# A change to a kernel

A Trainium2 kernel in Tile for eight cores. Each change is traced through the code before it is run; then its result is given, and at the end why.

## The inputs

From the reference program:

~~~python
kernel_name = 'mk_prb_d2_jaxref_r8_9c1601'
~~~

The reference program's inputs, by name, type and shape, before any split over the cores:

~~~text
L0_attn_hidden_states: bfloat16 [2, 1024, 256]
L0_attn_q_w: bfloat16 [256, 256]
L0_attn_q_b: bfloat16 [256]
L0_attn_k_w: bfloat16 [256, 256]
L0_attn_k_b: bfloat16 [256]
L0_attn_v_w: bfloat16 [256, 256]
L0_attn_v_b: bfloat16 [256]
L0_attn_o_w: bfloat16 [256, 256]
L0_attn_o_b: bfloat16 [256]
L0_ffn_W_up: bfloat16 [1024, 256]
L0_ffn_W_gate: bfloat16 [1024, 256]
L0_ffn_W_down: bfloat16 [256, 1024]
L1_attn_q_w: bfloat16 [256, 256]
L1_attn_k_w: bfloat16 [256, 256]
L1_attn_v_w: bfloat16 [256, 256]
L1_attn_q_b: bfloat16 [256]
L1_attn_k_b: bfloat16 [256]
L1_attn_v_b: bfloat16 [256]
L1_attn_out_w: bfloat16 [256, 256]
L1_attn_out_b: bfloat16 [256]
L1_ffn_SU_ug: bfloat16 [256]
L1_ffn_SU_dp: bfloat16 [1024]
L1_ffn_Wscale_ug: bfloat16 [2048]
L1_ffn_Wscale_dp: bfloat16 [256]
L1_ffn_W_up: bfloat16 [1024, 256]
L1_ffn_W_gate: bfloat16 [1024, 256]
L1_ffn_W_down: bfloat16 [256, 1024]
~~~

## The kernel

This version passes the check below. Lines that stand in the diff are not repeated here, as marked.

~~~python
import ml_dtypes
import numpy as np
from concourse import mybir
import concourse.bass as bass
AF = mybir.ActivationFunctionType
OP = mybir.AluOpType
AX = mybir.AxisListType
BF = mybir.dt.bfloat16
F32 = mybir.dt.float32
ALL = ("core_a", "core_b", "hbm")
GROUPS = [list(range(8))]
def input_shard_spec():
    spec = {"L0_attn_hidden_states": ("core_a", ("core_b", "hbm"), None)}
    for n in ("L0_attn_q_w", "L0_attn_k_w", "L0_attn_v_w", "L0_attn_o_w",
              "L1_attn_q_w", "L1_attn_k_w", "L1_attn_v_w", "L1_attn_out_w",
              "L0_ffn_W_up", "L0_ffn_W_gate",
              "L1_ffn_W_up", "L1_ffn_W_gate", "L1_ffn_W_down"):
        spec[n] = (ALL, None)
    spec["L0_ffn_W_down"] = (None, ALL)
    spec["L1_ffn_Wscale_dp"] = (ALL,)
    return spec
def _hadamard(n):
    h = np.ones((1, 1), np.float32)
    while h.shape[0] < n:
        h = np.block([[h, h], [h, -h]])
    return h.astype(np.float32)
def kernel(tc, ins, outs):
    nc = tc.nc
    V, S, G, PE, SP = nc.vector, nc.scalar, nc.gpsimd, nc.tensor, nc.sync
    out = outs[0]
    of = out[:, :, :].flatten_outer_dims()
    p = np.arange(128)
    h128 = _hadamard(128)
# ... lines 34 to 40 stand in the diff
    rope = np.zeros((128, 4, 2, 256), np.float32)
    rope[:, :, 0, :] = np.cos(ang).reshape(128, 4, 256)
    rope[:, :, 1, :] = (np.sin(ang) * sgn).reshape(128, 4, 256)
    rope_d = nc.inline_tensor(rope.transpose(1, 0, 2, 3).copy(), name="rope_tab")
    ET = mybir.EngineType
    with tc.sbuf_pool(name="sb", bufs=1) as sb, \
            tc.manual_schedule(engines={ET.PE, ET.Activation, ET.DVE, ET.Pool, ET.SP}):
        def T(shape, dt, name):
            return sb.tile(shape, dt, name=name)
        def mm(o, l, r, first, last=False):
            PE.matmul(o, lhsT=l, rhs=r, start=first, stop=last, skip_group_check=True)
        def fl(ap):
            return ap.rearrange("p a b -> p (a b)")
# ... lines 54 to 67 stand in the diff
        SP.dma_start(out=u0[:, 2, :].rearrange("p (t e) -> p t e", t=2),
                     in_=ins["L0_ffn_W_down"][:, :].rearrange("(t p) e -> p t e", p=128))
        ca = T([128, 256], BF, "ca")
        SP.dma_start(out=ca[:], in_=cst_a[:, :])
        wn0 = T([128, 256], BF, "wn0")
        x = T([128, 2, 256], BF, "x")
# ... lines 74 to 80 stand in the diff
        V.memset(rowb[:], 0.0)
        rows = {}
        for i, n in enumerate(("L0_attn_k_b", "L0_attn_v_b", "L0_attn_q_b", "L0_attn_o_b", "L1_attn_k_b",
                               "L1_attn_v_b", "L1_attn_q_b", "L1_attn_out_b")):
            rows[n] = rowb[:, i, :]
        def row_dma(n):
            SP.dma_start(out=rows[n][0:1, :], in_=ins[n][:].unsqueeze(0))
        wn1 = T([128, 256], BF, "wn1")
        for i, n in enumerate(("q", "k", "v", "out")):
            SP.dma_start(out=wn1[32 * i:32 * i + 32, :], in_=ins[f"L1_attn_{n}_w"][:, :])
        for n in ("L0_attn_k_b", "L0_attn_v_b", "L0_attn_q_b"):
            row_dma(n)
        u1 = T([128, 2, 256], BF, "u1")
        brA = T([12, 128], BF, "brA")
        SP.dma_start(out=cbm[:], in_=cst_b[:, :])
        SP.dma_start(out=brA[2:4, :], in_=ins["L1_ffn_SU_ug"][:].rearrange("(t p) -> t p", t=2))
        SP.dma_start(out=brA[4:12, :], in_=ins["L1_ffn_SU_dp"][:].rearrange("(t p) -> t p", t=8))
        SP.dma_start(out=u1[:, 0, :], in_=ins["L1_ffn_W_up"][:, :])
        SP.dma_start(out=u1[:, 1, :], in_=ins["L1_ffn_W_gate"][:, :])
        for n in ("L0_attn_o_b", "L1_attn_k_b", "L1_attn_q_b", "L1_attn_v_b"):
            row_dma(n)
        pid_sp = SP.partition_id()
        cs = T([128, 2, 256], F32, "cs")
        pos = SP.snap(pid_sp % 4)
        SP.dma_start(out=cs[:].unsqueeze(0).rearrange("a p b c -> p a b c"),
                     in_=rope_d[bass.ds(pos, 1), :, :, :].rearrange("a p b c -> p a b c"))
        d1 = T([32, 1024], BF, "d1")
        SP.dma_start(out=d1[:], in_=ins["L1_ffn_W_down"][:, :])
        dsc = T([32, 1], BF, "dsc")
        SP.dma_start(out=dsc[:], in_=ins["L1_ffn_Wscale_dp"][:].unsqueeze(1))
        row_dma("L1_attn_out_b")
        wrm = T([128, 512], BF, "wrm")
        V.memset(wrm[:], 0.0)
        ones = T([128, 256], BF, "ones")
        V.memset(ones[:], 0.0)
        V.memset(ones[0:1, :], 1.0)
        rsw = T([128, 2, 256], BF, "rsw")
        V.memset(rsw[:], 0.0)
        onesf = T([128, 128], F32, "onesf")
        V.memset(onesf[:], 1.0)
        pwr = T([128, 2], F32, "pwr")
        V.memset(pwr[:], -0.5)
        epsc = T([128, 1], F32, "epsc")
        V.memset(epsc[:], 1e-6)
        va = T([128, 2, 2, 130], BF, "va")
        V.memset(va[:, :, :, 128:130], 1.0)
        pid_v = V.partition_id()
        b4 = V.snap((pid_v // 4) * 4)
        dum = T([128, 1], F32, "dum")
        S.activation(dum[:], epsc[:], AF.Exp)
        psa = tc.psum_pool(name="psa", bufs=1)
        pa = psa.__enter__()
        nps = [0]
        def PS(bank, shape, dt, name):
            nps[0] += 1
            return pa.tile(shape, dt, name=name, tag=f"p{nps[0]}", bufs=1, offset=2048 * bank)
        def warm(n, cols=512, bank=7):
            w = PS(bank, [128, 512], F32, "w")
            for _ in range(n):
                mm(w[:, 0:cols], wrm[:, 0:128], wrm[:, 0:cols], True, True)
        asum = T([128, 3], F32, "asum")
        ajunk = T([128, 3, 256], BF, "ajunk")
        for i in range(3):
# ... lines 144 to 161 stand in the diff
            for t in range(2):
                V.tensor_scalar(xn[:, t, :], src[:, t, :], mv[:, t, 0:1], rs[:, t:t + 1], OP.subtract, OP.mult)
                for kt in range(2):
                    PE.transpose(pt[kt][:, t, :], xn[:, t, 128 * kt:128 * kt + 128], ident)
# ... lines 166 to 171 stand in the diff
            PE.transpose(pw0[:, kt, :], wn0[:, 128 * kt:128 * kt + 128], ident)
        wt0 = T([128, 256], BF, "wt0")
        S.copy(wt0[:], fl(pw0[:]))
# ... lines 175 to 181 stand in the diff
        tsum = T([128, 3], F32, "tsum")
        V.tensor_reduce(tsum[:], pas[:].rearrange("p (r c) -> p c r", c=3), AX.X, OP.add)
        scl = T([128, 3], F32, "scl")
        V.tensor_scalar(scl[:], tsum[:], 1.0 / 262144.0, 1e-8, OP.mult, OP.add)
        thr = T([128, 2, 3], F32, "thr")
        V.tensor_scalar(thr[:, 0, :], scl[:], 0.5, None, OP.mult)
        V.tensor_scalar(thr[:, 1, :], scl[:], -0.5, None, OP.mult)
# ... lines 189 to 226 stand in the diff
        ta = T([128, 4, 512], BF, "ta")
        gg = T([128, 4, 512], BF, "gg")
        def ffn0_mm(i, fp, bank):
            pf = PS(bank, [128, 2, 256], F32, "pf")
            for f in range(2):
                for kt in range(2):
                    mm(pf[:, f, :], e2[i][:, 2 * fp + f, kt, :], xt0[:, kt, :], kt == 0 and f == 0, kt == 1)
            return pf
        def ffn0_up(fp, bank):
            pf = ffn0_mm(0, fp, bank)
            S.activation(th[:, fp, :], fl(pf[:]), AF.Tanh, scale=hs0)
            V.scalar_tensor_tensor(ta[:, fp, :], th[:, fp, :], 1.0, fl(pf[:]), OP.add, OP.mult)
        def ffn0_gate(fp, bank, eng):
# ... lines 240 to 246 stand in the diff
        for t in range(2):
            mm(pk[t][:], ones[:, 0:128], rows["L0_attn_k_b"], True)
            for kt in range(2):
                mm(pk[t][:], xt0[:, kt, 128 * t:128 * t + 128], e0v[:, kt, 1, :], False, kt == 1)
            S.activation(mk[:, t, :], pk[t][:], AF.Relu, scale=-1.0)
            S.activation(mk[:, t, :], mk[:, t, :], AF.Exp, scale=-1.0)
            V.scalar_tensor_tensor(kp[:, t, :], pk[t][:], 0.0, mk[:, t, :], OP.max, OP.add)
        for t in range(2):
            mm(pv0[:, t, :], ones[:, 0:128], rows["L0_attn_v_b"], t == 0)
# ... lines 256 to 262 stand in the diff
                mm(pc[:, m, :], kp[:, t, 128 * m:128 * m + 128], va[:, t, m, :], m == 0 and t == 0, t == 1)
        kvm = T([128, 2, 128], F32, "kvm")
        V.tensor_tensor(kvm[:], pc[:, :, 0:128], mask.unsqueeze(1).to_broadcast([128, 2, 128]), OP.mult)
        kvs = T([128, 2, 17], F32, "kvs")
        V.tensor_copy(kvs[:, :, 16:17], pc[:, :, 128:129])
        V.tensor_reduce(kvs[:, :, 0:16], kvm[:].rearrange("p m (h e) -> p m e h", h=8), AX.X, OP.add)
# ... lines 269 to 288 stand in the diff
        cb = T([128, 12], F32, "cb")
        S.copy(cb[:], pcb[:])
        su_ug, su_dp = cb[:, 2:4], cb[:, 4:12]
# ... lines 292 to 347 stand in the diff
                mm(pu1[:, 2 * i + kt, :], u1[:, i, 128 * kt:128 * kt + 128], du[:, i, :], i == 0 and kt == 0, True)
# ... lines 349 to 362 stand in the diff
                mm(ph1[:, :, k2, :], nhad if (k2 == 1 and kt == 1) else had, utv[:, :, kt, :], k2 == 0 and kt == 0, kt == 1)
        wt3 = T([128, 2, 2, 128], BF, "wt3")
        for k2 in range(2):
            S.activation(wt3[:, :, k2, :], ph1[:, :, k2, :], AF.Copy, scale=su_ug[:, k2:k2 + 1])
# ... lines 367 to 375 stand in the diff
        ev = gat["ev"]
        def proj(pp, mi, n, m):
            bs = (rows[n], rsw[:, 1 - mi, :])
            for j, mm_ in enumerate((mi, mi + 4)):
                mm(pp[:, j, :], bs[j][:, 128 * m:128 * m + 128], ones[:, :], j == 0)
                for kt in range(2):
                    mm(pp[:, j, :], e1v[:, kt, mm_, 128 * m:128 * m + 128], xt1[:, kt, :], False, kt == 1)
        def ropes(dst, pp, m):
            ra = sb.tile([128, 2, 256], F32, name="ra", tag="ra", bufs=2)
            V.tensor_tensor(ra[:], pp[:], cs[:], OP.mult)
            V.tensor_tensor(dst[:, m, :], ra[:, 0, :], ra[:, 1, :], OP.add)
        qm = T([128, 2, 2, 2, 128], BF, "qm")
        def qmask(m):
            for e in range(2):
                V.tensor_scalar(qm[:, m, :, e, :], qT[:, m, :].rearrange("p (t c) -> p t c", t=2), par[:, e:e + 1], None, OP.mult)
        S.copy(x1[:], y0[:])
        pk0 = PS(0, [128, 2, 256], F32, "pk0")
        proj(pk0, 1, "L1_attn_k_b", 0)
        ropes(kT, pk0, 0)
        bcast("ek0", kT[:, 0, :])
        pv = PS(1, [128, 2, 256], F32, "pv")
        for t in range(2):
            mm(pv[:, t, :], ones[:, 0:128], rows["L1_attn_v_b"], t == 0)
            for kt in range(2):
                mm(pv[:, t, :], xt1[:, kt, 128 * t:128 * t + 128], e1v[:, kt, 2, :], False, kt == 1)
        vn = T([128, 2, 256], BF, "vn")
        S.copy(vn[:], pv[:])
        ev = gat["ev"]
        bcast("ev", fl(vn[:]))
        pq0 = PS(2, [128, 2, 256], F32, "pq0")
        proj(pq0, 0, "L1_attn_q_b", 0)
        ropes(qT, pq0, 0)
        qmask(0)
        h1 = T([128, 8, 256], BF, "h1")
        th1 = T([128, 8, 256], BF, "th1")
        gt1 = T([128, 8, 256], BF, "gt1")
        pgs = []
        def ffn1_gate(h, bank):
            pf = PS(bank, [128, 2, 256], F32, "pg")
            for f in range(2):
                for kt in range(2):
                    mm(pf[:, f, :], e3av[:, 2 * h + f, 1, kt, :], xt1[:, kt, :], kt == 0 and f == 0, kt == 1)
            S.activation(fl(th1[:, 2 * h:2 * h + 2, :]), fl(pf[:]), AF.Tanh, scale=0.5)
            pgs.append(pf)
        def ffn1_silu(h):
            V.scalar_tensor_tensor(fl(gt1[:, 2 * h:2 * h + 2, :]), fl(th1[:, 2 * h:2 * h + 2, :]), 1.0, fl(pgs[h][:]), OP.add, OP.mult)
        kb = [T([128, 4, 2, 128], BF, f"kb{m}") for m in range(2)]
        def kcopy(m):
            V.tensor_copy(kb[m][:].rearrange("p r t c -> p r (t c)"), ek[m][:, bass.ds(b4, 4), :])
        def vcopy():
            for t in range(2):
                V.tensor_copy(vb[:].rearrange("p (r t) h c -> p r t h c", t=2)[:, :, t, :, 0:16],
                              ev[:, bass.ds(b4, 4), 256 * t:256 * t + 256].rearrange("p r (h c) -> p r h c", h=16))
        ffn1_gate(0, 3)
        ffn1_gate(1, 6)
        ffn1_silu(0)
        kcopy(0)
        ffn1_silu(1)
        pk1 = PS(4, [128, 2, 256], F32, "pk1")
        proj(pk1, 1, "L1_attn_k_b", 1)
        ffn1_gate(2, 5)
        ffn1_gate(3, 7)
        ropes(kT, pk1, 1)
        bcast("ek1", kT[:, 1, :])
        y1 = None
        pus = [None] * 4
        def ffn1_up(f):
            h = f // 2
            if f % 2 == 0:
                pus[h] = PS(7, [128, 2, 256], F32, "pu")
            for kt in range(2):
# ... lines 447 to 468 stand in the diff
                dv = dst[:].rearrange("p (a b c) -> p a b c", b=2, c=32 * g)
                V.tensor_tensor(dv[:, :, 0, :], sv[:, :, 0, :], sv[:, :, 1, :], OP.add)
                V.tensor_tensor(dv[:, :, 1, :], sv[:, :, 0, :], sv[:, :, 1, :], OP.subtract)
                src, dst = dst, src
            wt4 = T([128, 8, 32], BF, "wt4")
            V.tensor_tensor(wt4[:], src[:].rearrange("p (t c) -> p t c", t=8),
                            su_dp.unsqueeze(2).to_broadcast([128, 8, 32]), OP.mult)
            bcast("e3b", fl(wt4[:]))
        e3b = gat["e3b"]
        e3bv = e3b[:].rearrange("p r (t c) -> p r t c", t=8)
        def ffn1_down(i):
            nonlocal y1
            if i == 0:
                y1 = PS(6, [128, 2, 256], F32, "y1")
                for t in range(2):
                    mm(y1[:, t, :], ones[:, 0:128], rows["L1_attn_out_b"], t == 0)
                return
            f = i - 1
            for t in range(2):
                mm(y1[:, t, :], h1[:, f, 128 * t:128 * t + 128], e3bv[:, :, f, :], False)
        pq1 = [None]
        def q1(j):
            if j == 0:
                pq1[0] = PS(7, [128, 2, 256], F32, "pq1")
            bs = (rows["L1_attn_q_b"], rsw[:, 1, :])
            mm(pq1[0][:, j, :], bs[j][:, 128:256], ones[:, :], j == 0)
            for kt in range(2):
                mm(pq1[0][:, j, :], e1v[:, kt, 4 * j, 128:256], xt1[:, kt, :], False, kt == 1)
            if j == 1:
# ... lines 498 to 591 stand in the diff
~~~

## The check

Each version is built for the chip and then run in the instruction-level simulator with its race detector on. The run must end, and the outputs must be finite and agree with the reference within bounds. A version can fail by a data race, a semaphore race, a deadlock, NaN or inf, wrong values, a read of memory that it has not written, or a refusal by the build. The simulator fills memory that was never written with NaN and refuses most reads of bytes that still belong to an earlier tile. Tile gives a tile its slot at its first write; tiles of one tag take their slots in the order in which the code first writes them, while other ready work may be reordered; a deadlock over slots is found when the kernel is built.

## Change 1, to the kernel above

~~~diff
--- before.py
+++ after.py
@@ -34,7 +34,12 @@
     eye = np.eye(128, dtype=np.float32)
     blk = (p[:, None] // 16 == p[None, :] // 16).astype(np.float32)
     cst_a = nc.inline_tensor(np.concatenate([eye, -eye], 1).astype(ml_dtypes.bfloat16), name="cst_a")
-    cst_b = nc.inline_tensor(np.concatenate([blk, h128, -h128], 1).astype(ml_dtypes.bfloat16), name="cst_b")
+    sel = np.zeros((128, 2, 128), np.float32)
+    for jp in range(2):
+        for c in range(4):
+            for d in range(16):
+                sel[16 * (4 * jp + c) + d, jp, 32 * c + d] = 1.0
+    cst_b = nc.inline_tensor(np.concatenate([blk, h128, -h128, sel.reshape(128, 256)], 1).astype(ml_dtypes.bfloat16), name="cst_b")
     inv = 1.0 / 10000.0 ** (np.arange(0, 16, 2, dtype=np.float32) / 16)
     ang = np.arange(1024, dtype=np.float32)[None, :] * inv[p % 8][:, None].astype(np.float32)
     sgn = np.where(p % 16 < 8, -1.0, 1.0)[:, None]
@@ -54,14 +59,15 @@
         gshape = {"easum": [128, 8, 3], "e0": [128, 8, 8, 32], "e2u": [128, 8, 256], "e2g": [128, 8, 256],
                   "ekv": [128, 8, 34], "e2b": [128, 8, 256], "e1": [128, 12, 8, 32], "e3a": [128, 8, 512], "ek0": [128, 8, 256],
                   "ev": [128, 8, 512], "ek1": [128, 8, 256], "e3b": [128, 8, 256], "fin0": [128, 8, 256],
-                  "fin1": [128, 8, 256]}
+                  "fin1": [128, 8, 256], "fin2": [128, 8, 256]}
         gat = {n: T(sh, F32 if n in ("easum", "ekv") else BF, n) for n, sh in gshape.items()}
         cctx = tc.collective(replica_groups=GROUPS, shared_outs=[t[:] for t in gat.values()], sems=len(gat))
         cc = cctx.__enter__()
         gsem = dict(zip(gat, cc.sems))
-        def bcast(n, src, pat="R p f -> S p R f"):
-            cc.remote_dma_broadcast_einops(gat[n][:], src, remote_sem=gsem[n], repeat=pat)
-            cc.wait_inc(gsem[n], 16, acquire=[gat[n][:]])
+        def bcast(n, src, pat="R p f -> S p R f", dst=None):
+            dst = gat[n][:] if dst is None else dst
+            cc.remote_dma_broadcast_einops(dst, src, remote_sem=gsem[n], repeat=pat)
+            cc.wait_inc(gsem[n], 16, acquire=[dst])
         u0 = T([128, 3, 256], BF, "u0")
         SP.dma_start(out=u0[:, 0, :], in_=ins["L0_ffn_W_up"][:, :])
         SP.dma_start(out=u0[:, 1, :], in_=ins["L0_ffn_W_gate"][:, :])
@@ -74,7 +80,7 @@
         SP.dma_start(out=x[:], in_=ins["L0_attn_hidden_states"][0, :, :].rearrange("(t p) d -> p t d", p=128))
         for i, n in enumerate(("q", "k", "v", "o")):
             (SP, SP, G, G)[i].dma_start(out=wn0[32 * i:32 * i + 32, :], in_=ins[f"L0_attn_{n}_w"][:, :])
-        cbm = T([128, 384], BF, "cbm")
+        cbm = T([128, 640], BF, "cbm")
         ident, nident = ca[:, 0:128], ca[:, 128:256]
         mask, had, nhad = cbm[:, 0:128], cbm[:, 128:256], cbm[:, 256:384]
         rowb = T([128, 8, 256], BF, "rowb")
@@ -144,18 +150,18 @@
             S.activation(ajunk[:, i, :], u0[:, i, :], AF.Abs, accum_out=asum[:, i:i + 1])
         easum = gat["easum"]
         bcast("easum", asum[:])
-        def ln_stats(src, tag):
-            mv = T([128, 2, 2], F32, f"mv{tag}")
-            ve = T([128, 2], F32, f"ve{tag}")
-            rs = T([128, 2], F32, f"rs{tag}")
-            for t in range(2):
-                st = T([128, 6], F32, f"st{tag}{t}")
-                V.bn_stats(out=st[:], in_=src[:, t, :])
-                V.bn_aggr(out=mv[:, t, :], in_=st[:])
-                V.tensor_scalar(ve[:, t:t + 1], mv[:, t, 1:2], 1e-5, None, OP.add)
-                G.tensor_tensor(rs[:, t:t + 1], ve[:, t:t + 1], pwr[:, 0:1], OP.pow)
-            return mv, rs
-        def ln_apply(src, mv, rs, tag):
+        ln = {}
+        def ln_stat(src, tag, t):
+            if t == 0:
+                ln[tag] = (T([128, 2, 2], F32, f"mv{tag}"), T([128, 2], F32, f"ve{tag}"), T([128, 2], F32, f"rs{tag}"))
+            mv, ve, rs = ln[tag]
+            st = T([128, 6], F32, f"st{tag}{t}")
+            V.bn_stats(out=st[:], in_=src[:, t, :])
+            V.bn_aggr(out=mv[:, t, :], in_=st[:])
+            V.tensor_scalar(ve[:, t:t + 1], mv[:, t, 1:2], 1e-5, None, OP.add)
+            G.tensor_tensor(rs[:, t:t + 1], ve[:, t:t + 1], pwr[:, 0:1], OP.pow)
+        def ln_apply(src, tag):
+            mv, _, rs = ln[tag]
             xn = T([128, 2, 256], BF, f"xn{tag}")
             xt = T([128, 2, 256], BF, f"xt{tag}")
             pt = [PS((3, 4)[kt], [128, 2, 128], BF, f"pt{tag}{kt}") for kt in range(2)]
@@ -166,6 +172,7 @@
             S.copy(xt[:, 0, :], fl(pt[0][:]))
             V.tensor_copy(xt[:, 1, :], fl(pt[1][:]))
             return xt
+        ln_stat(x, "0", 0)
         warm(8)
         pw0 = PS(0, [128, 2, 128], BF, "pw0")
         for kt in range(2):
@@ -175,7 +182,7 @@
         e0 = gat["e0"]
         bcast("e0", wt0[:].rearrange("p (a c) -> p a c", c=32), "R p a c -> S p a R c")
         e0v = e0[:].rearrange("p (k m) r c -> p k m (r c)", k=2)
-        mv0, rs0 = ln_stats(x, "0")
+        ln_stat(x, "0", 1)
         pas = PS(1, [128, 24], F32, "pas")
         mm(pas[:], onesf[:], fl(easum[:]), True, True)
         warm(5)
@@ -189,38 +196,31 @@
         hs0 = thr[:, 0, 0:1]
         tq = T([128, 3, 2, 256], BF, "tq")
         wt2 = T([128, 3, 256], BF, "wt2")
-        def quant(i, bank):
+        qps = {}
+        def quant_a(i, bank):
             V.tensor_scalar(tq[:, i, 0, :], u0[:, i, :], thr[:, 0, i:i + 1], None, OP.is_gt)
             V.tensor_scalar(tq[:, i, 1, :], u0[:, i, :], thr[:, 1, i:i + 1], None, OP.is_lt)
-            pw2 = PS(bank, [128, 2, 128], F32, "pw2")
+            pw2 = qps[i] = PS(bank, [128, 2, 128], F32, "pw2")
             for h in range(2):
                 mm(pw2[:, h, :], tq[:, i, 0, 128 * h:128 * h + 128], ident, h == 0)
                 mm(pw2[:, h, :], tq[:, i, 1, 128 * h:128 * h + 128], nident, False, True)
-            S.copy(wt2[:, i, :], fl(pw2[:]))
+        def quant_b(i):
+            S.copy(wt2[:, i, :], fl(qps[i][:]))
             bcast(("e2u", "e2g", "e2b")[i], wt2[:, i, :])
-        quant(0, 2)
-        xt0 = ln_apply(x, mv0, rs0, "0")
-        quant(1, 5)
-        quant(2, 1)
+        quant_a(0, 2)
+        quant_b(0)
+        xt0 = ln_apply(x, "0")
+        quant_a(1, 5)
+        quant_b(1)
+        quant_a(2, 6)
         vb = T([128, 8, 16, 32], BF, "vb")
-        G.memset(vb[:, :, :, 16:32], 0.0)
-        G.memset(vb[:, :, :, 16:17], 1.0)
+        V.memset(vb[:, :, :, 16:32], 0.0)
+        V.memset(vb[:, :, :, 16:17], 1.0)
+        e2 = [gat["e2u"][:].rearrange("p r (k c) -> p r k c", k=2), gat["e2g"][:].rearrange("p r (k c) -> p r k c", k=2)]
+        e2b = gat["e2b"]
         pid_g = G.partition_id()
         wsc = ins["L1_ffn_Wscale_ug"][:].rearrange("(a r p) -> a r p", a=2, r=8)
         G.dma_start(out=brA[0:2, :].unsqueeze(1), in_=wsc[:, bass.ds(pid_g, 1), :])
-        e2 = [gat["e2u"][:].rearrange("p r (k c) -> p r k c", k=2), gat["e2g"][:].rearrange("p r (k c) -> p r k c", k=2)]
-        e2b = gat["e2b"]
-        pw1 = PS(0, [128, 2, 128], BF, "pw1")
-        for kt in range(2):
-            PE.transpose(pw1[:, kt, :], wn1[:, 128 * kt:128 * kt + 128], ident)
-        wt1 = T([128, 2, 192], BF, "wt1")
-        S.copy(wt1[:, :, 0:128], pw1[:])
-        wsrc = pw1[:, :, 0:64].rearrange("p k (g a d) -> p k g a d", a=2, d=8)
-        wsv = wt1[:, :, 128:192].rearrange("p k (g a d) -> p k g a d", a=2, d=8)
-        for a in range(2):
-            S.copy(wsv[:, :, :, a, :], wsrc[:, :, :, 1 - a, :])
-        e1 = gat["e1"]
-        e1v = e1[:].rearrange("p (k m) r c -> p k m (r c)", k=2)
         warm(2)
         h0 = T([128, 8, 256], BF, "h0")
         th = T([128, 4, 512], BF, "th")
@@ -240,7 +240,7 @@
             pf = ffn0_mm(1, fp, bank)
             S.activation(gg[:, fp, :], fl(pf[:]), AF.Copy, scale=cprod[:])
             eng.tensor_tensor(fl(h0[:, 2 * fp:2 * fp + 2, :]), ta[:, fp, :], gg[:, fp, :], OP.mult)
-        pk = [PS((1, 5)[t], [128, 256], F32, f"pk{t}") for t in range(2)]
+        pk = [PS((1, 7)[t], [128, 256], F32, f"pk{t}") for t in range(2)]
         pv0 = PS(3, [128, 2, 256], F32, "pv0")
         mk = T([128, 2, 256], F32, "mk")
         kp = T([128, 2, 256], BF, "kp")
@@ -256,7 +256,11 @@
             for kt in range(2):
                 mm(pv0[:, t, :], xt0[:, kt, 128 * t:128 * t + 128], e0v[:, kt, 2, :], False, kt == 1)
         S.copy(va[:, :, :, 0:128], pv0[:].rearrange("p t (m c) -> p t m c", m=2))
+        cprod = T([128, 1], F32, "cprod")
         ffn0_up(0, 2)
+        quant_b(2)
+        G.tensor_scalar(cprod[:], scl[:, 0:1], scl[:, 1:2], scl[:, 2:3], OP.mult, OP.mult)
+        G.tensor_scalar(cprod[:], cprod[:], 0.5, None, OP.mult)
         pc = PS(1, [128, 2, 130], F32, "pc")
         for t in range(2):
             for m in range(2):
@@ -269,20 +273,30 @@
         ekv = gat["ekv"]
         bcast("ekv", fl(kvs[:]))
         ffn0_up(1, 0)
-        cprod = T([128, 1], F32, "cprod")
-        V.tensor_scalar(cprod[:], scl[:, 0:1], scl[:, 1:2], scl[:, 2:3], OP.mult, OP.mult)
-        V.tensor_scalar(cprod[:], cprod[:], 0.5, None, OP.mult)
         pq = PS(4, [128, 2, 256], F32, "pq")
         for m in range(2):
             mm(pq[:, m, :], rows["L0_attn_q_b"][:, 128 * m:128 * m + 128], ones[:, :], m == 0)
             for kt in range(2):
                 mm(pq[:, m, :], e0v[:, kt, 0, 128 * m:128 * m + 128], xt0[:, kt, :], False, kt == 1)
         mq = T([128, 2, 256], F32, "mq")
+        rq = T([128, 2, 256], F32, "rq")
         qp = T([128, 2, 256], BF, "qp")
         S.activation(mq[:], pq[:], AF.Relu, scale=-1.0)
         S.activation(mq[:], mq[:], AF.Exp, scale=-1.0)
-        V.scalar_tensor_tensor(fl(qp[:]), fl(pq[:]), 0.0, fl(mq[:]), OP.max, OP.add)
+        S.activation(rq[:], pq[:], AF.Relu)
+        G.tensor_tensor(fl(qp[:]), fl(rq[:]), fl(mq[:]), OP.add)
+        pw1 = PS(6, [128, 2, 128], BF, "pw1")
+        for kt in range(2):
+            PE.transpose(pw1[:, kt, :], wn1[:, 128 * kt:128 * kt + 128], ident)
         ffn0_up(2, 5)
+        wt1 = T([128, 2, 192], BF, "wt1")
+        S.copy(wt1[:, :, 0:128], pw1[:])
+        wsrc = pw1[:, :, 0:64].rearrange("p k (g a d) -> p k g a d", a=2, d=8)
+        wsv = wt1[:, :, 128:192].rearrange("p k (g a d) -> p k g a d", a=2, d=8)
+        for a in range(2):
+            S.copy(wsv[:, :, :, a, :], wsrc[:, :, :, 1 - a, :])
+        e1 = gat["e1"]
+        e1v = e1[:].rearrange("p (k m) r c -> p k m (r c)", k=2)
         bcast("e1", wt1[:].rearrange("p a (m c) -> p (a m) c", c=32), "R p a c -> S p a R c")
         pcb = PS(7, [128, 12], BF, "pcb")
         PE.transpose(pcb[:], brA[:], ident[0:12, 0:12])
@@ -292,56 +306,62 @@
         du = T([128, 2, 128], BF, "du")
         for i in range(2):
             G.tensor_scalar(du[:, i, :], ident, cb[:, i:i + 1], (1.0 / 32.0, 1.0 / 16.0)[i], OP.mult, OP.mult)
+        dscf = T([32, 1], F32, "dscf")
+        G.tensor_scalar(dscf[:], dsc[:], 1.0 / 32.0, None, OP.mult)
+        d1s = T([32, 1024], BF, "d1s")
+        ffn0_up(3, 3)
+        ffn0_gate(0, 2, V)
+        kvt = T([128, 34], F32, "kvt")
+        V.tensor_reduce(kvt[:], ekv[:, bass.ds(b4, 4), :].rearrange("p r f -> p f r"), AX.X, OP.add)
+        kbd = T([128, 2, 8, 17], BF, "kbd")
+        V.tensor_tensor(kbd[:], mask.rearrange("p (h e) -> p h e", h=8)[:, :, 0].unsqueeze(1).unsqueeze(3).to_broadcast([128, 2, 8, 17]),
+                        kvt[:].rearrange("p (m f) -> p m f", m=2).unsqueeze(2).to_broadcast([128, 2, 8, 17]), OP.mult)
+        ffn0_gate(1, 0, V)
+        an = T([128, 2, 256], BF, "an")
+        rz0 = T([128, 2, 16], F32, "rz0")
+        pn = []
+        for t in range(2):
+            pn.append(PS((1, 4)[t], [128, 16, 17], F32, f"pn{t}"))
+            for m in range(2):
+                mm(pn[t][:, 8 * m:8 * m + 8, :], qp[:, m, 128 * t:128 * t + 128], kbd[:, m, :, :], m == 0, True)
+        ffn0_gate(2, 5, V)
+        y0 = PS(6, [128, 2, 256], F32, "y0")
+        for t in range(2):
+            mm(y0[:, t, :], ones[:, 0:128], rows["L0_attn_o_b"], t == 0)
+            mm(y0[:, t, :], ident, x[:, t, :], False)
+        for t in range(2):
+            V.tensor_scalar(rz0[:, t, :], pn[t][:, :, 16], 1e-6, None, OP.add)
+        for t in range(2):
+            V.reciprocal(rz0[:, t, :], rz0[:, t, :])
+        for t in range(2):
+            V.tensor_tensor(an[:, t, :].rearrange("p (h e) -> p h e", h=16), pn[t][:, :, 0:16],
+                            rz0[:, t, :].unsqueeze(2).to_broadcast([128, 16, 16]), OP.mult)
+        ffn0_gate(3, 3, V)
+        for f in range(2):
+            for t in range(2):
+                mm(y0[:, t, :], h0[:, f, 128 * t:128 * t + 128], e2b[:, f, :], False)
+        pat = PS(1, [128, 2, 256], BF, "pat")
+        for t in range(2):
+            for m in range(2):
+                PE.transpose(pat[:, m, 128 * t:128 * t + 128], an[:, t, 128 * m:128 * m + 128], ident)
+        at0 = T([128, 2, 256], BF, "at0")
+        S.copy(at0[:], pat[:])
+        for f in range(2, 6):
+            for t in range(2):
+                mm(y0[:, t, :], h0[:, f, 128 * t:128 * t + 128], e2b[:, f, :], False)
+        for t in range(2):
+            for m in range(2):
+                mm(y0[:, t, :], at0[:, m, 128 * t:128 * t + 128], e0v[:, m, 3, :], False)
+        for t in range(2):
+            for f in range(6, 8):
+                mm(y0[:, t, :], h0[:, f, 128 * t:128 * t + 128], e2b[:, f, :], False, f == 7)
+        G.tensor_scalar(d1s[:], d1[:], dscf[:], None, OP.mult)
         for i, n in enumerate(("L1_attn_k_b", "L1_attn_q_b")):
             for a in range(2):
                 G.tensor_copy(rsw[0:1, i, :].rearrange("p (g a d) -> p g a d", a=2, d=8)[:, :, a, :],
                               rows[n][0:1, :].rearrange("p (g a d) -> p g a d", a=2, d=8)[:, :, 1 - a, :])
-        ffn0_up(3, 3)
-        ffn0_gate(0, 2, G)
-        ffn0_gate(1, 0, G)
-        kvt = T([128, 34], F32, "kvt")
-        V.tensor_reduce(kvt[:], ekv[:, bass.ds(b4, 4), :].rearrange("p r f -> p f r"), AX.X, OP.add)
-        kvtv = kvt[:].rearrange("p (m f) -> p m f", m=2)
-        kbd = T([128, 2, 136], BF, "kbd")
-        maskv = mask.rearrange("p (h e) -> p h e", h=8)
-        for m in range(2):
-            V.tensor_scalar(kbd[:, m, 128:136], maskv[:, :, 0], kvtv[:, m, 16:17], None, OP.mult)
-            V.tensor_tensor(kbd[:, m, 0:128].rearrange("p (h e) -> p h e", h=8), maskv,
-                            kvtv[:, m, 0:16].unsqueeze(1).to_broadcast([128, 8, 16]), OP.mult)
-        an = T([128, 2, 256], BF, "an")
-        rz0 = T([128, 2, 2, 8], F32, "rz0")
-        pn = []
-        for t in range(2):
-            pn.append(PS((1, 4)[t], [128, 2, 136], F32, f"pn{t}"))
-            for m in range(2):
-                mm(pn[t][:, m, :], qp[:, m, 128 * t:128 * t + 128], kbd[:, m, :], m == 0, True)
-        for t in range(2):
-            V.tensor_scalar(rz0[:, t, :, :], pn[t][:, :, 128:136], 1e-6, None, OP.add)
-        for t in range(2):
-            V.reciprocal(rz0[:, t, :, :], rz0[:, t, :, :])
-        for t in range(2):
-            for m in range(2):
-                V.tensor_tensor(an[:, t, 128 * m:128 * m + 128].rearrange("p (h e) -> p h e", h=8),
-                                pn[t][:, m, 0:128].rearrange("p (h e) -> p h e", h=8),
-                                rz0[:, t, m, :].unsqueeze(2).to_broadcast([128, 8, 16]), OP.mult)
-        ffn0_gate(2, 5, V)
-        ffn0_gate(3, 3, V)
-        y0 = PS(6, [128, 2, 256], F32, "y0")
-        for t in range(2):
-            mm(y0[:, t, :], ones[:, 0:128], rows["L0_attn_o_b"], t == 0)
-            mm(y0[:, t, :], ident, x[:, t, :], False)
-        pat = PS(1, [128, 2, 256], BF, "pat")
-        for t in range(2):
-            for m in range(2):
-                PE.transpose(pat[:, m, 128 * t:128 * t + 128], an[:, t, 128 * m:128 * m + 128], ident)
-        at0 = T([128, 2, 256], BF, "at0")
-        S.copy(at0[:], pat[:])
-        for f in range(4):
-            for t in range(2):
-                mm(y0[:, t, :], h0[:, f, 128 * t:128 * t + 128], e2b[:, f, :], False)
-        for t in range(2):
-            for m in range(2):
-                mm(y0[:, t, :], at0[:, m, 128 * t:128 * t + 128], e0v[:, m, 3, :], False)
+        ln_stat(y0, "1", 0)
+        ln_stat(y0, "1", 1)
         pu1 = PS(0, [128, 4, 128], F32, "pu1")
         for i in range(2):
             for kt in range(2):
@@ -349,14 +369,11 @@
         ut = T([128, 4, 128], BF, "ut")
         S.copy(ut[:], pu1[:])
         utv = ut[:].rearrange("p (i k) c -> p i k c", i=2)
-        for f in range(4, 8):
-            for t in range(2):
-                mm(y0[:, t, :], h0[:, f, 128 * t:128 * t + 128], e2b[:, f, :], False, f == 7)
-        par = T([128, 2], F32, "par")
-        pm = mask.rearrange("p (a b) -> p a b", b=32)
-        mv1, rs1 = ln_stats(y0, "1")
-        for e in range(2):
-            V.tensor_reduce(par[:, e:e + 1], pm[:, :, 16 * e:16 * e + 1].rearrange("p a b -> p (a b)"), AX.X, OP.max)
+        pd1 = PS(1, [128, 8, 32], BF, "pd1")
+        for t in range(8):
+            PE.transpose(pd1[:, t, :], d1s[:, 128 * t:128 * t + 128], ident[0:32, 0:32])
+        dt_ = T([128, 256], BF, "dt_")
+        S.copy(dt_[:], fl(pd1[:]))
         ph1 = PS(2, [128, 2, 2, 128], F32, "ph1")
         for k2 in range(2):
             for kt in range(2):
@@ -367,9 +384,17 @@
         e3a = gat["e3a"]
         e3av = e3a[:].rearrange("p r (i k c) -> p r i k c", i=2, k=2)
         bcast("e3a", wt3[:].rearrange("p a b c -> p (a b c)"))
+        ph2 = PS(5, [128, 256], F32, "ph2")
+        mm(ph2[:], had, dt_[:], True, True)
+        wa = T([128, 256], F32, "wa")
+        S.copy(wa[:], ph2[:])
+        warm(4)
+        par = T([128, 2], F32, "par")
+        pm = mask.rearrange("p (a b) -> p a b", b=32)
+        for e in range(2):
+            V.tensor_reduce(par[:, e:e + 1], pm[:, :, 16 * e:16 * e + 1].rearrange("p a b -> p (a b)"), AX.X, OP.max)
         x1 = T([128, 2, 256], F32, "x1")
-        warm(4)
-        xt1 = ln_apply(y0, mv1, rs1, "1")
+        xt1 = ln_apply(y0, "1")
         kT = T([128, 2, 256], BF, "kT")
         qT = T([128, 2, 256], BF, "qT")
         ek = [gat["ek0"], gat["ek1"]]
@@ -447,22 +472,8 @@
                 mm(pus[h][:, f % 2, :], e3av[:, f, 0, kt, :], xt1[:, kt, :], kt == 0 and f % 2 == 0, kt == 1)
             if f % 2 == 1:
                 V.tensor_tensor(h1[:, 2 * h:2 * h + 2, :], gt1[:, 2 * h:2 * h + 2, :], pus[h][:], OP.mult)
-        dt_ = T([128, 256], BF, "dt_")
-        def down_weights():
-            dscf = T([32, 1], F32, "dscf")
-            V.tensor_scalar(dscf[:], dsc[:], 1.0 / 32.0, None, OP.mult)
-            d1s = T([32, 1024], BF, "d1s")
-            V.tensor_scalar(d1s[:], d1[:], dscf[:], None, OP.mult)
-            pd1 = PS(7, [128, 8, 32], BF, "pd1")
-            for t in range(8):
-                PE.transpose(pd1[:, t, :], d1s[:, 128 * t:128 * t + 128], ident[0:32, 0:32])
-            V.tensor_copy(dt_[:], fl(pd1[:]))
         def down_hadamard():
-            ph2 = PS(7, [128, 256], F32, "ph2")
-            mm(ph2[:], had, dt_[:], True, True)
-            wa = T([128, 256], F32, "wa")
             wb = T([128, 256], F32, "wb")
-            V.tensor_copy(wa[:], ph2[:])
             src, dst = wa, wb
             for g in (1, 2, 4):
                 sv = src[:].rearrange("p (a b c) -> p a b c", b=2, c=32 * g)
@@ -498,94 +509,148 @@
                 ropes(qT, pq1[0], 1)
                 qmask(1)
                 kcopy(1)
-        fin = [gat["fin0"], gat["fin1"]]
-        chunks = [(qt, m, jp, kp2) for qt in range(2) for m in range(2) for jp in range(2) for kp2 in range(4)]
+        tiles = ((0, 128), (128, 64), (192, 64))
+        chunks = [(ti, m, jp, kc) for ti in range(3) for m in range(2) for jp in range(2) for kc in range((4, 2, 2)[ti])]
         prs = [None] * 32
-        po = {}
+        po, ost = {}, {}
+        onek = T([128, 32], BF, "onek")
+        G.memset(onek[:], 1.0)
+        wop = T([128, 4, 256], BF, "wop")
+        selv = cbm[:, 384:640].rearrange("p (j c) -> p j c", j=2)
         def scores(ci):
-            qt, m, jp, kp2 = chunks[ci]
-            s = PS(2 * (ci % 2), [128, 2, 2, 256], F32, "s")
-            for kt in range(2):
+            ti, m, jp, kc = chunks[ci]
+            q0, qw = tiles[ti]
+            nk = 256 // qw
+            s = PS(2 * (ci % 2), [128, 2, nk, 2 * qw], F32, "s")
+            for kk in range(nk):
+                b = kc * nk + kk
                 for j in range(2):
                     r0 = 32 * (2 * jp + j)
-                    mm(s[:, j, kt, :], kb[m][r0:r0 + 32, kp2, kt, :],
-                       qm[r0:r0 + 32, m, qt, :, :].rearrange("p a b -> p (a b)"), kt == 0, True)
-            prs[ci] = sb.tile([128, 2, 2, 2, 128], BF, name="pr", tag="pr", bufs=7)
+                    mm(s[:, j, kk, :], kb[m][r0:r0 + 32, b // 2, b % 2, :],
+                       qm[r0:r0 + 32, m, q0 // 128, :, q0 % 128:q0 % 128 + qw], kk == 0, True)
+            prs[ci] = sb.tile([128, 2, nk, 2, qw], BF, name="pr", tag="pr", bufs=7)
             S.activation(prs[ci][:].rearrange("p a b c d -> p (a b c d)"),
                          s[:].rearrange("p a b c -> p (a b c)"), AF.Exp, scale=0.25)
         def values(ci):
-            qt, m, jp, kp2 = chunks[ci]
-            if jp == 0 and kp2 == 0:
-                po[qt, m] = PS(4 + m, [128, 2, 128], F32, "po")
-            for kt in range(2):
+            ti, m, jp, kc = chunks[ci]
+            qw = tiles[ti][1]
+            nk = 256 // qw
+            if ti < 2:
+                if jp == 0 and kc == 0:
+                    po[ti, m] = PS(4 + m, [128, 2, qw], F32, "po")
+                o, z = po[ti, m][:, jp, :], None
+            else:
+                if kc == 0 and (m == 1 or jp == 0):
+                    po[ti, m, jp] = PS((4, 4, 5, 7)[2 * m + jp], [128, 2, 2 - m, qw], F32, "po2")
+                t = po[ti, m, 0 if m == 0 else jp]
+                o, z = t[:, 0, jp * (1 - m), :], t[:, 1, jp * (1 - m), :]
+            fresh = kc == 0 and (jp == 0 or (ti == 2 and m == 1))
+            for kk in range(nk):
+                b = kc * nk + kk
+                last = b == 7
                 for j in range(2):
                     for e in range(2):
                         c = 2 * j + e
-                        mm(po[qt, m][32 * c:32 * c + 32, jp, :], vb[:, 2 * kp2 + kt, 8 * m + 4 * jp + c, :],
-                           prs[ci][:, j, kt, e, :], jp == 0 and kp2 == 0 and kt == 0, kp2 == 3 and kt == 1)
-        ost = {}
-        def norm_a(qt, m):
-            o = T([128, 2, 128], BF, f"oT{qt}{m}")
-            (S.copy if qt == 1 and m == 1 else V.tensor_copy)(o[:], po[qt, m][:])
-            ost[qt, m] = o
-        def norm_b(qt, m):
-            pt = PS(4 + m, [128, 2, 4, 32], BF, "pto")
+                        mm(o[32 * c:32 * c + 32, :], vb[:, b, 8 * m + 4 * jp + c, :], prs[ci][:, j, kk, e, :],
+                           fresh and kk == 0, last)
+                if z is not None:
+                    for j in range(2):
+                        for e in range(2):
+                            c = 2 * j + e
+                            mm(z[32 * c:32 * c + 32, :], onek[:], prs[ci][:, j, kk, e, :], False, last)
+        def norm_a(ti, m):
+            o = T([128, 2, tiles[ti][1]], BF, f"oT{ti}{m}")
+            V.tensor_copy(o[:], po[ti, m][:])
+            ost[ti, m] = o
+        def norm_b(ti, m):
+            qw = tiles[ti][1]
+            pt = PS(4 + m, [qw, 2, 4, 32], BF, "pto")
             for g in range(2):
-                PE.transpose(pt[:, g, :, :].rearrange("p a b -> p (a b)"), ost[qt, m][:, g, :], ident)
-            rz = T([128, 2, 4], F32, f"rz{qt}{m}")
+                PE.transpose(pt[:, g, :, :].rearrange("p a b -> p (a b)"), ost[ti, m][:, g, :], ident)
+            rz = T([qw, 2, 4], F32, f"rz{ti}{m}")
             V.reciprocal(rz[:], pt[:, :, :, 16])
-            on = T([128, 2, 4, 16], BF, f"on{qt}{m}")
-            V.tensor_tensor(on[:], pt[:, :, :, 0:16], rz[:].unsqueeze(3).to_broadcast([128, 2, 4, 16]), OP.mult)
-            ost[qt, m] = on
-        def norm_c(qt, m):
-            pt = PS(4 + m, [128, 128], BF, "ptc")
-            PE.transpose(pt[:], ost[qt, m][:].rearrange("p a b c -> p (a b c)"), ident)
-            ot = T([128, 128], BF, f"ot{qt}{m}")
+            on = T([qw, 2, 4, 16], BF, f"on{ti}{m}")
+            V.tensor_tensor(on[:], pt[:, :, :, 0:16], rz[:].unsqueeze(3).to_broadcast([qw, 2, 4, 16]), OP.mult)
+            ost[ti, m] = on
+        def norm_c(ti, m):
+            qw = tiles[ti][1]
+            pt = PS(4 + m, [128, qw], BF, "ptc")
+            PE.transpose(pt[:], ost[ti, m][:].rearrange("p a b c -> p (a b c)"), ident[0:qw, 0:qw])
+            ot = T([128, qw], BF, f"ot{ti}{m}")
             V.tensor_copy(ot[:], pt[:])
-            ost[qt, m] = ot
-        def norm_d(qt, m):
-            mm(y1[:, qt, :], ost[qt, m][:], e1v[:, m, 3, :], False, m == 1)
-        def store(qt):
-            res = T([128, 256], BF, f"res{qt}")
-            V.tensor_tensor(res[:], y1[:, qt, :], x1[:, qt, :], OP.add)
-            bcast(f"fin{qt}", res[:])
-            SP.dma_start(out=of.rearrange("(r t p) d -> t p r d", t=2, p=128)[qt], in_=fin[qt][:])
+            ost[ti, m] = ot
+        def yrows(ti):
+            q0, qw = tiles[ti]
+            return slice(q0 % 128, q0 % 128 + qw), q0 // 128
+        def norm_d(ti, m):
+            r, t = yrows(ti)
+            mm(y1[r, t, :], ost[ti, m][:], e1v[:, m, 3, :], False, m == 1)
+        def norm_z(m, jps):
+            t = po[2, m, 0 if m == 0 else jps[0]]
+            n = len(jps)
+            rz = T([128, n, 64], F32, f"rzz{m}{jps[0]}")
+            V.reciprocal(rz[:], t[:, 1, :, :])
+            at = T([128, n, 64], BF, f"at{m}{jps[0]}")
+            V.tensor_tensor(at[:], t[:, 0, :, :], rz[:], OP.mult)
+            ost[2, m, jps[0]] = at
+        def norm_y(m, jps):
+            r, t = yrows(2)
+            for i, jp in enumerate(jps):
+                mm(y1[r, t, :], ost[2, m, jps[0]][:, i, :], wop[:, 2 * m + jp, :], False, m == 1 and jp == 1)
+        def out_weights(m):
+            pw = PS(7, [128, 2, 256], F32, "pwo")
+            for jp in range(2):
+                mm(pw[:, jp, :], selv[:, jp, :], e1v[:, m, 3, :], jp == 0, True)
+            V.tensor_copy(wop[:, 2 * m:2 * m + 2, :], pw[:])
+        def store(ti):
+            r, t = yrows(ti)
+            qw = tiles[ti][1]
+            res = T([128, 256], BF, f"res{ti}")
+            V.tensor_tensor(res[r, :], y1[r, t, :], x1[r, t, :], OP.add)
+            f = gat[f"fin{ti}"]
+            bcast(f"fin{ti}", res[r, :], dst=f[r, :, :])
+            SP.dma_start(out=of.rearrange("(r t p) d -> t p r d", t=256 // qw, p=qw)[tiles[ti][0] // qw], in_=f[r, :, :])
         side = {i: [] for i in range(34)}
         side[0] += [lambda: ffn1_silu(2), lambda: ffn1_silu(3)]
         side[3] += [lambda: q1(0), lambda: q1(1)]
-        side[4].append(down_weights)
         side[5].append(down_hadamard)
         for f in range(8):
             side[7 + 2 * (f // 2)].append(lambda f=f: ffn1_up(f))
         for i in range(9):
-            side[17 + 2 * (i // 2)].append(lambda i=i: ffn1_down(i))
-        for k, (qt, m) in enumerate(((0, 0), (0, 1), (1, 0))):
-            c0 = 8 * k + 12
+            side[15 + 2 * (i // 2)].append(lambda i=i: ffn1_down(i))
+        for c0, ti, m in ((10, 0, 0), (18, 0, 1), (22, 1, 0), (26, 1, 1)):
             for d, fn in ((0, norm_a), (1, norm_b), (3, norm_c)):
-                side[c0 + d].append(lambda fn=fn, qt=qt, m=m: fn(qt, m))
-        side[25] += [lambda: norm_d(0, 0), lambda: norm_d(0, 1), lambda: store(0)]
+                side[c0 + d].append(lambda fn=fn, ti=ti, m=m: fn(ti, m))
+        side[17].append(lambda: out_weights(0))
+        side[19].append(lambda: out_weights(1))
+        side[23] += [lambda: norm_d(0, 0), lambda: norm_d(0, 1), lambda: store(0)]
+        side[31] += [lambda: norm_d(1, 0), lambda: norm_d(1, 1), lambda: store(1), lambda: norm_z(0, (0, 1))]
+        done = 0
         for ci in range(32):
             scores(ci)
-            if ci == 3:
+            if ci == 2:
                 vcopy()
             if ci % 2 == 0 and ci >= 4:
-                if ci >= 6:
-                    values(ci - 5)
-                values(ci - 4)
-            if ci % 2 == 1 and ci > 2:
-                warm(1, 256 if 7 <= ci <= 25 and ci != 15 else 512, 6 if ci < 17 else 7)
-                if not 7 <= ci <= 25 or ci == 15:
-                    warm(1, 256, 6 if ci < 17 else 7)
+                while done < ci - 1:
+                    values(done)
+                    done += 1
+            if ci % 2 == 1 and 2 < ci < 29:
+                busy = 7 <= ci <= 23
+                warm(1, 256 if busy else 512, 6 if ci < 15 else 7)
+                if not busy:
+                    warm(1, 256, 6 if ci < 15 else 7)
             elif ci < 6:
                 warm(2, 384, 6)
             for fn in side[ci]:
                 fn()
-        for ci in range(27, 32):
+        for ci in range(done, 32):
             values(ci)
-            if ci == 28:
-                norm_d(1, 0)
-        for fn in (norm_a, norm_b, norm_c, norm_d):
-            fn(1, 1)
-        store(1)
+            if ci == 29:
+                norm_z(1, (0,))
+        norm_y(0, (0, 1))
+        norm_y(1, (0,))
+        norm_z(1, (1,))
+        norm_y(1, (1,))
+        store(2)
         psa.__exit__(None, None, None)
         cctx.__exit__(None, None, None)
~~~

### Trace

1. Hunks in order.
- `cst_b` grows to 640 columns with `sel`.
- `fin2` joins `gshape`, and `bcast` gains `dst`.
- `cbm` becomes 640 wide.
- `ln_stats` splits into `ln_stat` per t.
- `quant` splits into `quant_a`/`quant_b`. The third quantized weight moves to bank 6, `vb` memsets go to V, and `pw1` moves to bank 6, later.
- `pk[1]` moves to bank 7, `cprod` to G, and `rq` is new with a G add.
- The first-layer tail is reordered: `kbd` [128,2,8,17], `pn` [128,16,17], `d1s` on G, `pd1` in bank 1, `ph2` in bank 5.
- Attention is cut into three query tiles (128, 64, 64), with `onek`, `wop`, `norm_z`, `norm_y`, `out_weights`, three stores and a new side schedule.

2. `cbm`: `SP.dma_start(out=cbm[:], in_=cst_b[:, :])` moves all columns. 128+128+128+256 = 640 on both sides, and `selv` reads 384:640. Written before read.

3. Does any early bank get a new tile while an old one has a later reader?
- Bank 1: `pas`, `pk[0]`, `pc`, `pn[0]`, `pat`, `pd1`.
- Bank 7: warm, `pk[1]`, `pcb`, warm.
- Bank 6: third `pw2`, read by `quant_b(2)` after `ffn0_up(0, 2)`; then `pw1`, read by the S copies; then `y0`, whose first write follows them in the code.
- Bank 5: second `pw2`, up(2), gate(2), `ph2`.
- Bank 0: `pw0`, up(1), gate(1), `pu1`.
- Bank 2: `pw2`, up(0), gate(0), `ph1`.
- Bank 4: `pt`, `pq`, `pn[1]`, `pt`.
- Bank 3: `pt`, `pv0`, up(3), gate(3), `pt`.

In each list the last read is written before the next first write, so no queue waits on its own later instruction.

4. `cprod` on G reads `scl`, a V result in SBUF, and is produced before the first `ffn0_gate`. The add `G.tensor_tensor(fl(qp[:]), fl(rq[:]), fl(mq[:]), OP.add)` has SBUF operands only, as the Trainium skill's PSUM page demands of GpSimd. The value is relu(q)+exp(-relu(-q)), equal to the old max form. The body of `ffn0_gate` is partly left out, but its printed part only needs `cprod`, `ta` and `gg`.

5. `kbd`: is the broadcast legal and right? `mask[...][:, :, 0]` is [128,8], then [128,1,8,1], giving three free dimensions; `kvt` gives [128,2,1,17]. Element (p,m,h,e) is blk[p,16h]·kvt[p,17m+e], and e=16 is the key sum. `pn` uses 272 fp32 = 1088 bytes, within one bank. m=0 starts; m=1 writes columns whose bits were cleared, so it overwrites. `an` index 16(8m+h)+e matches 128m+16h+e.

6. Cycle between V and PE in this stretch?
- V: h0(0), `kvt`, `kbd`, h0(1), h0(2), `rz0`, `an`, h0(3).
- PE: gate 0, gate 1, `pn`, gate 2, `y0` bias, gate 3, f 0–1, `pat`, f 2–5, `at0`, f 6–7.

`pn` needs `kbd`, which needs no later PE work; `pat` needs `an`, which needs `pn`. The order is acyclic. `dscf` and `d1s` on G come before `pd1`, and `wa` before `down_hadamard`. `par` is written before `qmask`. The `rsw` copies precede `proj`.

7. Chunks. ti=0: m0 is 0–7, m1 is 8–15. ti=1: m0 is 16–19, m1 is 20–23. ti=2: 24–27 and 28–31. That is 32 in all. `s` is [128,2,nk,2qw]: 2·2·256 or 2·4·128 fp32, both 4096 bytes, and j selects the bank. Start at kk==0 clears bank j, and later kk hit clear columns. Each j is one row tile with its own bank, so two row tiles never share a bank. The moving slice [32,2,qw] against a flat output has the form of `e3bv[:, :, f, :]`, a [128,8,32] operand into 256 columns, so the element counts agree.

8. The values loop.
- ci=4: values 0,1,2. ci=6: 3,4. ci=10: 7,8. ci=18: 15,16. ci=22: 19,20. ci=26: 23,24. ci=30: 27,28. Then 29,30,31 after the loop.
- `pr` has 7 slots. The peak is five live, at ci=4 (0–4).
- `vcopy` at ci=2 precedes the first values.

9. Banks 4 and 5.
- norm_a(0,0) at 10 follows values(7); `ptc` at 13; po[1,0] first written by values(16) at 18.
- norm_a(0,1) at 18 follows values(15); `ptc` at 21; po[1,1] by values(20) at 22.
- norm_a(1,0) at 22 follows 19; `ptc` at 25; po[2,0] by values(24) at 26.
- norm_a(1,1) at 26 follows 23; `ptc` at 29; po[2,1,0] by values(28) at 30.

Every reuse comes after the earlier reader, with one step to spare at the tightest.

10. Banks 6 and 7. Warm uses bank 6 while ci<15, and `y1` opens at side[15], after the ci=15 warm chose bank 7. Bank 7 holds gate(3), read by silu(3) at 0; `pq1` at 3; `pu` at 7–13; warms from 15 to 27; `pwo` at 17 and 19, each copied out by V; finally po[2,1,1] from values(30), after the loop. No live tile is overlapped.

11. `has_written` in tile 2. For m=0, fresh holds only at jp=0, kc=0, kk=0, when each c starts its own quadrant. The z matmuls come after all four with start False, find bits clear and overwrite. jp=1 uses other columns. For m=1 each jp has its own tile and its own start. Does one c's start erase another's sum? The skill's PSUM page scopes the clear to bank × written quadrant, and 32c is one quadrant, so no.

12. `norm_z` for m=0 at side[31] needs values 24–27, finished at 30. For m=1, jp=0 it runs after values(29), the last of 28–29. z is written on all 128 partitions through `onek` [128,32], so the reciprocal reads nothing unwritten and a positive sum. The rows of `at` with d≥16 meet zero rows of `wop`: `sel` sets only 32c+d with d<16, and `selv.T @ Wo` puts row 16(4jp+c)+d at 32c+d. This agrees with the order (jp, c, d) in `norm_c`.

13. `y1`: ti=1 writes [0:64,1,:] and ti=2 [64:128,1,:], with M=64 at start partitions 0 and 64, both permitted column starts. The group started over the whole bank at side[15], and all `ffn1_down` calls end at 23, queued ahead of `norm_d(0, 0)`. V reads of `y1` between PE writes are same-bank pairs within one tensor, which are serialized. `ident[0:qw, 0:qw]` fits the 64-row transpose.

14. Stores. `t=256 // qw` gives 2 or 4; indices 0, 2, 3 cover rows 0–127, 128–191, 192–255 of every rank's block. For ti=2, `res[64:128]` is the only part written and the only part sent, into `f[64:128]`, and the output DMA reads the same slice. Does a 64-partition broadcast still raise the semaphore by 16? The builder's splitting is not printed. 64 divides by 16, so the skill's rule for k gives all 16 engines, and `acquire=[dst]` names exactly the bytes read. `fin2` has its own semaphore through `sems=len(gat)`.

15. Space: `fin2` 4096 bytes, `rq` 2048, `wop` 2048, `cbm` 512 and small tiles. The total is not formed here, and the growth is modest.

16. No fault was found. The riskiest new access is the half-partition broadcast `bcast(f"fin{ti}", res[r, :], dst=f[r, :, :])`, closed by the matching `acquire=[dst]` and the 64-row split over 16 engines. Next is bank 5 at ci=29/30, closed by the side schedule. The forecast is that the version passes, with remaining doubt in the collective's handling of partition slices.

Verdict before the run: it passes the check (chance of passing: 82 in 100).

### Result

The version passed the check.

## Why change 1 passed

A near version deadlocked:

~~~text
concourse.bass_interp.DeadlockException: Deadlock detected!
Tile pf_340 (needed by I-341, InstMatmult from kernel.py::56) is waiting for a slot of tag 'p17' of pool 'psa' (bufs=1); live tiles on the bytes of that tag's free slots: pw1_281.
If tiles on the same bytes must be live at the same time, give one of them other bytes, for example with offset= or a larger ring window.
Core 0, ins I-342, InstMatmult from kernel.py::56 deadlocked waiting for instruction I-341, InstMatmult from kernel.py::56 to start in instruction I-342
Core 0, ins I-343, InstMatmult from kernel.py::56 deadlocked waiting for instruction I-342, InstMatmult from kernel.py::56 to start in instruction I-343
[cut]
~~~

From that version to this one:

~~~diff
--- before.py
+++ after.py
@@ -222,7 +222,4 @@
         wsc = ins["L1_ffn_Wscale_ug"][:].rearrange("(a r p) -> a r p", a=2, r=8)
         G.dma_start(out=brA[0:2, :].unsqueeze(1), in_=wsc[:, bass.ds(pid_g, 1), :])
-        pw1 = PS(0, [128, 2, 128], BF, "pw1")
-        for kt in range(2):
-            PE.transpose(pw1[:, kt, :], wn1[:, 128 * kt:128 * kt + 128], ident)
         warm(2)
         h0 = T([128, 8, 256], BF, "h0")
@@ -289,4 +286,7 @@
         S.activation(rq[:], pq[:], AF.Relu)
         G.tensor_tensor(fl(qp[:]), fl(rq[:]), fl(mq[:]), OP.add)
+        pw1 = PS(6, [128, 2, 128], BF, "pw1")
+        for kt in range(2):
+            PE.transpose(pw1[:, kt, :], wn1[:, 128 * kt:128 * kt + 128], ident)
         ffn0_up(2, 5)
         wt1 = T([128, 2, 192], BF, "wt1")
~~~

The easiest place to break was PSUM slot order around `pw1`. Its readers, `S.copy(wt1[:, :, 0:128], pw1[:])` and the two `wsv` copies, now stand after `ffn0_up(2, 5)`. Under `manual_schedule` each listed engine's queue keeps code order, and a tile's bytes are free only after its last access, read or write.

The near version kept `pw1 = PS(0, ...)` before `warm(2)`. `ffn0_up(1, 0)` then needed bank 0 on PE while `pw1_281` was live. Its release needed S copies queued behind the `ffn0_up(1, 0)` Tanh, which needs those same matmuls: a cycle. Counting `PS` calls in that version makes tag `p17` the `pf` of `ffn0_up(1, 0)`, which fits the message. The message supplies the rule and the live tile; the Tanh link comes from the code.

This version puts `pw1 = PS(6, ...)` just before `ffn0_up(2, 5)`. The previous bank 6 tile, the third `pw2`, is read by `quant_b(2)`, already ahead of it on S. The next, `y0`, is first written after the copies. `ffn0_up(2, 5)` and the `pf` tiles use other banks, so S reaches the copies.

On a chip. No chip run of this version is shown, and a pass in the simulator leaves that open.

The trace in hindsight. The forecast was right. Step 3 decided it: its bank 6 and bank 0 lists name the order the near version broke. False steps:
- Step 4, "The body of `ffn0_gate` is partly left out": a hunk prints it whole.
- Step 7, "two row tiles never share a bank": bank 2·(ci%2)+j receives rows from 32j for jp=0 and from 64+32j for jp=1. The Exp read of the earlier `s` tile separates them.
- Step 14, "the skill's rule for k gives all 16 engines", repeated in step 16 as what closes the wait: the 16 is 8 senders adding 2 each.

The result settles, for the simulator, the doubts about the half-partition broadcast and about space. Step 15 formed no total.

To carry over. When a PSUM tile's readers move later on one engine's queue under a manual schedule, check that no tile on the same bank is first written in between with a reader ahead of them on that queue.
